# A change to a kernel

A Trainium2 kernel in raw Bass. Each change is traced through the code before it is run; then its result is given, and at the end why.

## The inputs

From the reference program:

~~~python
kernel_name = 'mk_adaln_d1_jaxref_r8_2db6c0'
_drawn_inputs = setup_inputs
def setup_inputs(seed: int=0):
    np.random.seed(seed)
    _w = jnp.asarray
    def _L0_attn_setup():
        import jax, jax.numpy as jnp
        import numpy as np
        BH = 32
        BW = 32
        key = jax.random.key(seed)
        k1, k2, k3, k4 = jax.random.split(key, 4)
        B, S, K, N = (2, 256, 512, 512)
        data = jax.random.normal(k1, (B, S, K), dtype=jnp.float32)
        weight = jax.random.normal(k2, (N, K), dtype=jnp.float32) * 0.02
        bias = jax.random.normal(k3, (N,), dtype=jnp.float32) * 0.02
        Nb, Kb = (N // BH, K // BW)
        block_on = jax.random.uniform(k4, (Nb, Kb)) < 0.3
        mask = jnp.repeat(jnp.repeat(block_on, BH, axis=0), BW, axis=1).astype(jnp.int32)
        return {'data': data, 'mask': mask, 'weight': weight, 'bias': bias}
    _L0_attn_in = _L0_attn_setup()
    def _L0_ffn_setup():
        import jax, jax.numpy as jnp
        import numpy as np
        DIM = 512
        HID = 1376
        R = 16
        SCALING = 32.0 / 16.0
        def _lora_linear(x, w, a, b):
            base = jnp.einsum('bsd,od->bso', x, w)
            low = jnp.einsum('bsr,or->bso', jnp.einsum('bsd,rd->bsr', x, a), b)
            return base + low * SCALING
        key = jax.random.key(seed)
        ks = jax.random.split(key, 10)
        s_in = 1.0 / np.sqrt(DIM)
        s_hid = 1.0 / np.sqrt(HID)
        return {'x': jax.random.normal(ks[0], (4, 256, DIM), jnp.float32), 'w1': jax.random.normal(ks[1], (HID, DIM), jnp.float32) * s_in, 'w3': jax.random.normal(ks[2], (HID, DIM), jnp.float32) * s_in, 'w2': jax.random.normal(ks[3], (DIM, HID), jnp.float32) * s_hid, 'lora_A1': jax.random.normal(ks[4], (R, DIM), jnp.float32) * s_in, 'lora_B1': jax.random.normal(ks[5], (HID, R), jnp.float32) * 0.02, 'lora_A3': jax.random.normal(ks[6], (R, DIM), jnp.float32) * s_in, 'lora_B3': jax.random.normal(ks[7], (HID, R), jnp.float32) * 0.02, 'lora_A2': jax.random.normal(ks[8], (R, HID), jnp.float32) * s_hid, 'lora_B2': jax.random.normal(ks[9], (DIM, R), jnp.float32) * 0.02}
    _L0_ffn_in = _L0_ffn_setup()
    _L0_c = _w((lambda *s: np.random.randn(*s).astype(np.float32) * 0.05)(2, 512))
    _L0_wmod = _w((lambda *s: np.random.randn(*s).astype(np.float32) * 0.05)(512, 6 * 512) * 512 ** (-0.5))
    _d = {'L0_attn_data': _L0_attn_in['data'], 'L0_attn_mask': _L0_attn_in['mask'], 'L0_attn_weight': _L0_attn_in['weight'], 'L0_attn_bias': _L0_attn_in['bias'], 'L0_ffn_w1': _L0_ffn_in['w1'], 'L0_ffn_w3': _L0_ffn_in['w3'], 'L0_ffn_w2': _L0_ffn_in['w2'], 'L0_ffn_lora_A1': _L0_ffn_in['lora_A1'], 'L0_ffn_lora_B1': _L0_ffn_in['lora_B1'], 'L0_ffn_lora_A3': _L0_ffn_in['lora_A3'], 'L0_ffn_lora_B3': _L0_ffn_in['lora_B3'], 'L0_ffn_lora_A2': _L0_ffn_in['lora_A2'], 'L0_ffn_lora_B2': _L0_ffn_in['lora_B2'], 'L0_c': _L0_c, 'L0_wmod': _L0_wmod}
    _x0 = _d['L0_attn_data']
    _d['L0_attn_data'] = jax.random.normal(jax.random.fold_in(jax.random.key(seed), 1), (2, 512, 512), dtype=_x0.dtype)
    del _x0
    return _d
def setup_inputs(seed=0):
    import zlib
    import numpy as np
    out = dict(_drawn_inputs(seed))
    spreads = {}
    factors = {'L0_attn_bias': 8.0}
    for name, (base, spread) in spreads.items():
        noise = np.random.default_rng([zlib.crc32(name.encode()), seed]).standard_normal(out[name].shape)
        drawn = base * np.exp(spread * noise) if base else spread * noise
        out[name] = jnp.asarray(drawn.astype(out[name].dtype))
    for name, factor in factors.items():
        out[name] = (out[name] * factor).astype(out[name].dtype)
    return out
~~~

## The kernel

This version passes the check below. Parts that the changes do not touch are left out, as marked.

~~~python
from contextlib import ExitStack
import numpy as np
import concourse.bass as bass
from concourse import mybir
P = 128
ALU = mybir.AluOpType
ACT = mybir.ActivationFunctionType
AX = mybir.AxisListType
F32 = mybir.dt.float32
F32R = mybir.dt.float32r
I32 = mybir.dt.int32
B, S, D, HID, R = 2, 512, 512, 1376, 16
# ... lines 13 to 16 left out
KT = D // P
T = S // P
TILES = B * T
NORMS = 2 * TILES
HT = -(-HID // P)
WIDTH = [min(P, HID - j * P) for j in range(HT)]
NB = D // BLOCK
HALF = D // 2
SLOTS = 4
WARM_MATMULS = 12
RANKS = 4 * R
QUAD = 32
SHIFT_A, SCALE_A, GATE_A, SHIFT_F, SCALE_F, GATE_F = range(6)
A2_COLS = -(-HT // 2) * P
LORA_B2, LORA_B13 = 0, 2 * D
LORA_A13 = LORA_B13 + HID
LORA_A2 = LORA_A13 + D
LORA_COLS = LORA_A2 + A2_COLS
LORA_CUTS = [(LORA_B13, LORA_B13 + 2 * P), (LORA_A13, LORA_A2 + P), (LORA_B13 + 2 * P, LORA_A13),
             (LORA_B2, LORA_B13), (LORA_A2 + P, LORA_COLS)]
LORA_A = (1, 4)
LORA_LATE = (2, 4)
def lora_start(n):
    return sum(hi - lo for i, (lo, hi) in enumerate(LORA_CUTS[0:n]) if (i in LORA_LATE) == (n in LORA_LATE))
LORA_RAW = lora_start(3) + 2 * D
# ... lines 42 to 49 stand in the diff
NORM_A, NORM_F = (0, 2), (1, 3)
X1_POOL = (0, 1)
# ... lines 52 to 54 left out
def piece_mid(s):
    return (1, 2) if s == 2 else None
def piece_late(s):
    return (0, 2) if s == 1 else (s, 2) if 2 <= s < HT else None
def pieces_up(s):
    return [(s + 1, 0), (s + 1, 1)] if s + 1 < HT else []
PIECES = [(0, 0), (0, 1)]
for step in range(HT):
    PIECES += pieces_up(step) + [p for p in (piece_mid(step), piece_late(step)) if p]
PIECE = {p: r for r, p in enumerate(PIECES)}
GATE_SLOT = PIECE[HT - 1, 0] % SLOTS
GATED_SLOTS = (PIECE[HT - 1, 1] % SLOTS, PIECE[HT - 2, 2] % SLOTS)
# ... lines 67 to 77 left out
SIDE = {job: n for n, job in enumerate(SIDE_JOBS)}
def build(nc, x, x_cols, mask, weight, bias, ffn, lora, c, wmod_ca, wmod_sa, wmod, identity, consts, out):
# ... lines 80 to 82 left out
    with ExitStack() as ctx:
        def sb(name, shape, dt=F32, at=ctx):
            return at.enter_context(nc.sbuf_tensor(name, shape, dt))
        def sem(name):
            return ctx.enter_context(nc.semaphore(name))
        xt = sb("xt", [P, B, T, D])
        ht_hi = [sb(f"ht_hi{b}", [P, KT, S], F32R) for b in range(B)]
        ht_lo = [sb(f"ht_lo{b}", [P, KT, S], F32R) for b in range(B)]
        work = sb("work", [P, T, D])
        raw = sb("raw", [P, SLOTS, D])
        g = sb("g", [P, S])
        g_hi = [sb(f"g_hi{n}", [P, S], F32R) for n in range(2)]
        g_lo = [sb(f"g_lo{n}", [P, S], F32R) for n in range(2)]
# ... lines 96 to 102 stand in the diff
        total = sb("total", [P, T])
        moments = sb("moments", [P, 4, T, 2])
# ... lines 105 to 111 stand in the diff
                up_lo.append(sb(f"w13_lo{j}", [P, KT, 2, WIDTH[j]], F32R, at))
                down_hi.append(sb(f"w2_hi{j}", [P, D], F32R, at))
                down_lo.append(sb(f"w2_lo{j}", [P, D], F32R, at))
        up_hi, up_lo, down_hi, down_lo = [], [], [], []
        weight_tiles(range(1), ctx)
        with ExitStack() as early:
            wa_hi, wa_lo = [None] * B, [None] * B
            for b in (1, 0):
                wa_hi[b] = sb(f"wa_hi{b}", [P, KT, D], F32R, early)
                wa_lo[b] = sb(f"wa_lo{b}", [P, KT, D], F32R, early)
            ca_sb = sb("ca_sb", [P, KT, KT, P], at=early)
            sa_sb = sb("sa_sb", [P, KT, D], at=early)
            uv_parts = sb("uv_parts", [P, D], F32R, early)
            norm_rows = sb("norm_rows", [P, S], F32R, early)
            wmod_sb = sb("wmod_sb", [P, KT, 4 * D], at=early)
            wa = sb("wa", [P, KT, D], at=early)
            mask_sb = sb("mask_sb", [P, KT, D], I32, at=early)
            mask_part = sb("mask_part", [P, KT * NB], at=early)
            block_on = sb("block_on", [P, KT * NB], at=early)
            ct = sb("ct", [P, KT + 1, B + 1], at=early)
            silu_c = sb("silu_c", [P, KT, QUAD], at=early)
            uv_cols = sb("uv_cols", [P, KT, QUAD], at=early)
            norm_cols = sb("norm_cols", [P, T * (P + QUAD)], F32R, early)
# ... lines 135 to 140 stand in the diff
            ident = sb("ident", [P, P], at=early)
        weight_tiles(range(1, HT), ctx)
        gate_row_b = raw[:, GATE_SLOT]
# ... lines 144 to 150 stand in the diff
        up_a = ctx.enter_context(nc.psum_tensor("up_a", [P, S], F32))
        up_b = ctx.enter_context(nc.psum_tensor("up_b", [P, S], F32))
        side = [ctx.enter_context(nc.psum_tensor(f"side{n}", [P, 512], F32)) for n in range(2)]
# ... lines 154 to 160 left out
        x_loaded = [[sem(f"x_loaded{b}_{t}") for t in range(T)] for b in range(B)]
        xc_loaded = [[sem(f"xc_loaded{b}_{k}") for k in range(KT)] for b in range(B)]
# ... lines 163 to 169 left out
        lora_loaded = [sem(f"lora_loaded{n}") for n in range(len(LORA_CUTS))]
        raw_loaded = [sem(f"raw_loaded{n}") for n in range(SLOTS)]
        warm_ready = sem("warm_ready")
        silu_c_cleared = sem("silu_c_cleared")
        silu_c_ready = sem("silu_c_ready")
# ... lines 175 to 181 stand in the diff
        mask_out = sem("mask_out")
        block_on_ready = sem("block_on_ready")
# ... lines 184 to 217 left out
        gate_high_ready = sem("gate_high_ready")
        gate_parts_ready = sem("gate_parts_ready")
        gate_spread = sem("gate_spread")
# ... lines 221 to 237 left out
        low_by_dve = sem("low_by_dve")
        attn_out = sem("attn_out")
# ... lines 240 to 246 stand in the diff
        w_ready = sem("w_ready")
        down_summed = sem("down_summed")
# ... lines 249 to 262 left out
        def f32(ap):
            return ap.bitcast(F32)
# ... lines 265 to 271 left out
        def x_chunk(b, k):
            return (work, raw)[b][:, k]
        def scale_col(b, k):
            return uv_cols[:, k, 2 * b:2 * b + 1]
        def weight_parts(r):
            j, n = PIECES[r]
            if n < 2:
                half = slice(n * KT // 2, (n + 1) * KT // 2)
                src = raw[:, r % SLOTS, 0:KT * WIDTH[j]].rearrange("p (k m n) -> p k m n", k=KT // 2, m=2)
                return src, up_hi[j][:, half], up_lo[j][:, half]
            return raw[0:WIDTH[j], r % SLOTS], down_hi[j][0:WIDTH[j]], down_lo[j][0:WIDTH[j]]
        def gated(j):
            return raw[0:WIDTH[j], GATED_SLOTS[j % 2]]
        def gated_at(s):
            i = s - HT
            return {1: (1, 2)}.get(i, (i + 1,) if 2 <= i < HT - 1 else ())
        def lora_place(n):
            start, (lo, hi) = lora_start(n), LORA_CUTS[n]
# ... lines 290 to 293 left out
        def merge_bank(r):
            return (up_a, up_b)[r] if r < FIRST_MERGES else side[SIDE[("merge", r)] % 2]
# ... lines 296 to 308 left out
        def load_gates(queue, n, b):
            dst = (gate_row, gate_row_b)[b] if n else gate_row_a[b]
# ... lines 311 to 317 left out
        def _(sp):
# ... lines 319 to 352 left out
            for r in range(3 * HT):
# ... lines 354 to 361 left out
                if r >= SLOTS:
                    sp.wait_ge(w_ready, r - SLOTS + 1)
                else:
                    sp.wait_ge(x_low_ready[1], r + 1)
                sp.dma_start(raw[:, r % SLOTS], ffn[r]).then_inc(raw_loaded[r % SLOTS], 16)
            for b in range(B):
                sp.wait_ge(gates_ready, 2)
                if b:
                    sp.wait_ge(w_ready, PIECE[HT - 1, 0] + 1)
# ... lines 371 to 376 left out
        def _(pool):
# ... lines 378 to 399 left out
            def x_low(k):
                pool.wait_ge(x_high_ready[1], k + 1)
                nc.gpsimd.tensor_tensor(ht_lo[1][:, k], x_chunk(1, k), f32(ht_hi[1][:, k]), ALU.subtract
                                        ).then_inc(x_low_ready[1], 1)
            def low(t):
                pool.wait_ge(high_ready, KT + t + 1)
                src = work[:, t].rearrange("p (k s) -> p k s", k=KT)
# ... lines 407 to 424 stand in the diff
                nc.gpsimd.tensor_tensor(xt[:, 0, t], mid[t], xt[:, 0, t], ALU.add).then_inc(x1_by_pool, 1)
            def add_x2(n):
# ... lines 427 to 431 left out
            x_low(1)
            root(NORM_A[0], slice(0, T))
# ... lines 434 to 460 stand in the diff
                    add_x2(n)
        @block.scalar
        def _(act):
# ... lines 464 to 471 left out
            def ca_evacuate(k):
# ... lines 473 to 475 left out
                nc.scalar.activation(mod_rows[:, 0:P], up_b[:, 0:P], ACT.Copy).then_inc(ca_rows_ready, 1)
            def sa_evacuate():
                act.wait_ge(sa_out, 1)
                act.wait_ge(ca_cols_out, KT)
                nc.scalar.activation(mod_rows[:, 0:P], up_b[:, 0:P], ACT.Copy).then_inc(sa_rows_ready, 1)
            def mod_evacuate():
                act.wait_ge(mod_out, 1)
                act.wait_ge(gates_ready, 1)
                nc.scalar.activation(mod_rows[:], up_b[:, 0:HALF], ACT.Copy).then_inc(mod_rows_ready, 1)
            def x_high(b, k):
                act.wait_ge(xc_loaded[b][k], 16)
                nc.scalar.activation(ht_hi[b][:, k], x_chunk(b, k), ACT.Copy).then_inc(x_high_ready[b], 1)
# ... lines 488 to 498 left out
            def means():
                i = NORM_A[1]
                act.wait_ge(summed, T)
                nc.scalar.activation(total[:], total[:], ACT.Copy, scale=-1.0 / D).then_inc(summed, 1)
                act.wait_ge(summed, T + 1)
                nc.scalar.activation(moments[:, i, :, 0], total[:], ACT.Copy, scale=-1.0).then_inc(moments_ready[i], 1)
# ... lines 505 to 525 left out
            def norm_rows_evacuate(b):
# ... lines 527 to 529 left out
                nc.scalar.activation(norm_rows[0:TILE_ROWS], moments_bank(b)[0:TILE_ROWS], ACT.Copy
                                     ).then_inc(norm_rows_ready, 1)
            def uv_high():
                act.wait_ge(uv_selected, 1)
                nc.scalar.activation(uv_parts[:], up_a[:], ACT.Copy).then_inc(uv_high_ready, 1)
            def gate_abs(n):
                act.wait_ge(gate_out, n + 1)
                act.wait_ge(*((cols_out, 1) if n else (sa_cols_out, 1)))
                nc.scalar.activation(mod_rows[:, 0:P], gate_bank(n)[:, 0:P], ACT.Abs, scale=2.0
# ... lines 539 to 545 stand in the diff
                act.wait_ge(attn_out, T)
                nc.scalar.activation(ht_hi[0][:, q], turn_bank(q)[:], ACT.Identity, bias=shift[:, q, 0:1],
                                     scale=one_plus[:, q, 0:1]).then_inc(high_ready, 1)
# ... lines 549 to 553 left out
            def modulate_tile(t):
                act.wait_ge(turned, KT + t + 1)
                act.wait_ge(cols_ready, 1)
                src = side[SIDE[("turn", t)] % 2]
                for k in range(KT):
                    last = nc.scalar.activation(
                        work[:, t, k * P:(k + 1) * P], src[:, k * P:(k + 1) * P], ACT.Identity,
                        bias=shift[:, k, 1:2], scale=one_plus[:, k, 1:2])
                last.then_inc(h_by_act, 1)
                act.wait_ge(*h_done(KT + t))
                act.wait_ge(attn_out, TILES)
                nc.scalar.activation(ht_hi[1][:, :, t * P:(t + 1) * P], work[:, t].rearrange("p (k s) -> p k s", k=KT),
                                     ACT.Copy).then_inc(high_ready, 1)
# ... lines 567 to 570 left out
            def weight_high(r):
                act.wait_ge(merged, r + 1)
                src, dst, _ = weight_parts(r)
                nc.scalar.activation(dst, src, ACT.Copy).then_inc(w_high_ready, 1)
            def gated_high(j):
                act.wait_ge(down_scaled, j + 1)
                nc.scalar.activation(down_hi[j][0:WIDTH[j]], gated(j), ACT.Copy).then_inc(gated_high_ready, 1)
            def lora_high(n):
                lo, hi = LORA_CUTS[n]
                act.wait_ge(lora_loaded[n], 16)
                nc.scalar.activation(parts[:, lo:hi], lora_place(n), ACT.Copy).then_inc(parts_high_ready, 1)
            ca_evacuate(0)
            act.dma_start(const[:], consts).then_inc(const_loaded, 16)
# ... lines 584 to 603 left out
            act.wait_ge(gate_spread, 1)
            nc.scalar.activation(gate_row_a[0], up_b[:], ACT.Copy).then_inc(gate_copied, 1)
# ... lines 606 to 623 left out
            for s in range(B * HT):
# ... lines 625 to 638 left out
                nc.scalar.activation(g_hi[s % 2][0:w], g[0:w], ACT.Copy).then_inc(g_high_ready, 1)
# ... lines 640 to 650 left out
        def _(dve):
# ... lines 652 to 657 left out
            def moment(i, n, src):
                if n >= 2:
                    dve.wait_ge(moments_ready[i], n - 1)
                nc.vector.bn_stats(stats[:, i, n % 2], src).then_inc(stats_ready[i], 1)
# ... lines 662 to 666 left out
            def norm(b, n, t):
                i = NORM_F[b]
                dve.wait_ge(rstd_ready[i], n + 1)
                nc.vector.tensor_scalar(work[:, t], xt[:, b, t], moments[:, i, n, 0:1], rstd[:, i, n:n + 1],
                                        ALU.subtract, ALU.mult).then_inc(normed, 1)
            def centres():
                dve.wait_ge(rstd_ready[NORM_F[0]], 2)
                nc.vector.scalar_tensor_tensor(centre[:], moments[:, NORM_F[0], 0:2, 0], -1.0, rstd[:, NORM_F[0], 0:2],
                                               ALU.mult, ALU.mult).then_inc(centre_ready, 2)
            def norm_parts(b):
# ... lines 677 to 680 left out
                if b:
                    nc.vector.tensor_scalar(variance, variance, 1.0 / D, None, ALU.mult).then_inc(sums_scaled, 1)
# ... lines 683 to 697 left out
            def whole(q):
                dve.wait_ge(high_ready, q + 1)
                nc.vector.tensor_scalar(hbuf[:, q % 2], turn_bank(q)[:], one_plus[:, q, 0:1], shift[:, q, 0:1],
                                        ALU.mult, ALU.add).then_inc(h_by_dve, 1)
# ... lines 702 to 705 left out
            def x_first():
                dve.wait_ge(xc_loaded[0][0], 16)
                nc.vector.tensor_copy(ht_hi[0][:, 0], x_chunk(0, 0)).then_inc(x_first_ready, 1)
# ... lines 709 to 718 left out
            def columns_f():
                dve.wait_ge(cols_out, 1)
                src = up_b[:, 0:HALF].rearrange("p (c v h b) -> p v h c b", c=2, v=2, h=2)
# ... lines 722 to 729 left out
            def mask_weight(k):
# ... lines 731 to 737 left out
                nc.vector.tensor_tensor(tile, tile, block_on[:, blocks].unsqueeze(2).broadcast_to([P, NB, BLOCK]),
                                        ALU.mult).then_inc(wa_masked, 1)
            def masked_weight_low(b, k):
                dve.wait_ge(wa_high_ready[b], k + 1)
                nc.vector.scalar_tensor_tensor(wa_lo[b][:, k], wa[:, k], scale_col(b, k), f32(wa_hi[b][:, k]),
                                               ALU.mult, ALU.subtract).then_inc(wa_low_ready[b], 1)
# ... lines 744 to 747 left out
            def uv_split():
                dve.wait_ge(uv_high_ready, 1)
                dve.wait_ge(const_loaded, 16)
                nc.vector.scalar_tensor_tensor(uv_parts[:], f32(uv_parts[:]), const[:, KEEP_UV:KEEP_UV + 1],
                                               up_a[:], ALU.mult, ALU.add).then_inc(uv_ready, 1)
            def gates_of(n):
                dst = (gates_a, gates_f)[n]
                dve.wait_ge(gate_abs_ready, n + 1)
                nc.vector.tensor_scalar(dst[:], gate_bank(n)[:, 0:P], 0.0, -0.5, ALU.is_ge, ALU.add
                                        ).then_inc(gate_sign_ready, 1)
                dve.wait_ge(gate_sign_ready, n + 1)
                nc.vector.scalar_tensor_tensor(dst[:], mod_rows[:, 0:P], 2 * GATE_MIN, dst[:], ALU.max, ALU.mult
# ... lines 760 to 766 stand in the diff
                keep = KEEP_A if n in LORA_A else KEEP_B
                dve.wait_ge(parts_high_ready, n + 1)
                dve.wait_ge(const_loaded, 16)
                nc.vector.scalar_tensor_tensor(parts[:, lo:hi], f32(parts[:, lo:hi]), const[:, keep:keep + 1],
                                               lora_place(n), ALU.mult, ALU.add).then_inc(parts_ready, 1)
            def attn_gate(b, i):
# ... lines 773 to 780 left out
                nc.vector.scalar_tensor_tensor(mid[b * T + t], attn[b][t][:], rstd[:, NORM_A[b], t:t + 1], gate_row_a[b],
                                               ALU.mult, ALU.mult).then_inc(attn_gated, 1)
# ... lines 783 to 786 left out
            def merge(r):
                src, _, _ = weight_parts(r)
                j, n = PIECES[r]
                rows = WIDTH[j] if n == 2 else P
                cols = D if n == 2 else KT * WIDTH[j]
                dve.wait_ge(raw_loaded[r % SLOTS], 16 * (r // SLOTS + 1))
                dve.wait_ge(merge_out, r + 1)
                w = raw[0:rows, r % SLOTS, 0:cols]
                nc.vector.scalar_tensor_tensor(w, merge_bank(r)[0:rows, 0:cols], SCALING, w,
                                               ALU.mult, ALU.add).then_inc(merged, 1)
            def weight_low(r):
                src, high, low_part = weight_parts(r)
                dve.wait_ge(w_high_ready, r + 1)
                nc.vector.tensor_tensor(low_part, src, f32(high), ALU.subtract).then_inc(w_ready, 1)
            def gate_weights(j):
# ... lines 802 to 807 left out
                nc.vector.tensor_tensor(gated(j), gated(j), gate_row_b[0:w], ALU.mult).then_inc(down_scaled, 1)
# ... lines 809 to 813 left out
            def down_end(n):
# ... lines 815 to 820 left out
                nc.vector.tensor_tensor(work[:, t], acc[t][:], gate_row[:], ALU.mult).then_inc(down_gated, 1)
# ... lines 822 to 843 left out
            moment_a(0, 2)
            moment_a(0, 3)
# ... lines 846 to 853 stand in the diff
            gate_split()
            masked_weight_low(1, 3)
# ... lines 856 to 885 left out
            for s in range(B * HT):
# ... lines 887 to 904 left out
                nc.vector.tensor_tensor(g[0:w], up_b[0:w], g[0:w], ALU.mult).then_inc(g_ready, 1)
# ... lines 906 to 937 left out
        def _(pe):
            def free_side(job):
                n = SIDE[job]
                if n < 2:
                    pe.wait_ge(*h_done(2 + n))
                else:
                    kind, index = SIDE_JOBS[n - 2]
                    if kind == "gate":
                        pe.wait_ge(gates_ready, 2)
                    elif kind == "turn":
                        pe.wait_ge(*h_done(KT + index))
                    else:
                        pe.wait_ge(merged, index + 1)
                return side[n % 2]
            def turn(q):
# ... lines 953 to 958 left out
                dst = turn_bank(q)
                for t in range(T):
                    last = nc.tensor.transpose(dst[:, t * P:(t + 1) * P], work[:, t, q * P:(q + 1) * P], ident[:])
                last.then_inc(turned, 1)
            def turn_tile(t):
                dst = free_side(("turn", t))
                pe.wait_ge(normed, 2 + t + 1)
                for k in range(KT):
                    last = nc.tensor.transpose(dst[:, k * P:(k + 1) * P], work[:, t, k * P:(k + 1) * P], ident[:])
                last.then_inc(turned, 1)
            def rows_ca(k):
# ... lines 970 to 972 left out
                for i in range(KT):
                    last = nc.tensor.matmul(up_b[i * QUAD:(i + 1) * QUAD, 0:P], silu_c[:, i], ca_sb[:, k, i],
                                            start=True, stop=True)
                last.then_inc(ca_out, 1)
# ... lines 977 to 982 left out
            def rows_sa():
                pe.wait_ge(sa_loaded, 16)
                pe.wait_ge(ca_rows_ready, KT)
                for k in range(KT):
                    for q in range(KT):
                        last = nc.tensor.matmul(up_b[q * QUAD:(q + 1) * QUAD, 0:P], silu_c[:, k],
                                                sa_sb[:, k, q * P:(q + 1) * P], start=(k == 0), stop=(k == KT - 1))
                last.then_inc(sa_out, 1)
# ... lines 991 to 994 left out
            def uv():
# ... lines 996 to 998 left out
                for k in range(KT):
                    last = nc.tensor.matmul(up_a[k * QUAD:(k + 1) * QUAD], uv_cols[:, k], wa[:, k],
                                            start=True, stop=True)
                last.then_inc(uv_out, 1)
# ... lines 1003 to 1007 left out
            def turn_moments(b):
# ... lines 1009 to 1012 left out
                dst = moments_bank(b)
                for t in range(T):
                    last = nc.tensor.transpose(dst[0:TILE_ROWS, t * P:(t + 1) * P],
                                               f32(norm_cols[:, t * P:t * P + TILE_ROWS]), ident[:])
                last.then_inc(norm_rows_out, 1)
            def mod_rows_f():
                pe.wait_ge(wmod_f_loaded, 16)
                pe.wait_ge(gate_copied, 1)
                for k in range(KT):
                    for q in range(4):
                        at = ((SHIFT_F, SCALE_F)[q // 2] - GATE_A) * D + q % 2 * HALF
                        last = nc.tensor.matmul(up_b[q * QUAD:(q + 1) * QUAD, 0:HALF], silu_c[:, k],
                                                wmod_sb[:, k, at:at + HALF], start=(k == 0), stop=(k == KT - 1))
                last.then_inc(mod_out, 1)
            def columns_f():
                pe.wait_ge(mod_rows_ready, 1)
                for c in range(2):
                    last = nc.tensor.transpose(up_b[:, c * P:(c + 1) * P], mod_rows[:, c * P:(c + 1) * P], ident[:])
                last.then_inc(cols_out, 1)
            def gate_rows(n):
                at = ((GATE_F if n else GATE_A) - GATE_A) * D
                dst = free_side(("gate", 1)) if n else up_b
# ... lines 1035 to 1039 left out
                for k in range(KT):
                    for q in range(KT):
                        last = nc.tensor.matmul(dst[q * QUAD:(q + 1) * QUAD, 0:P], silu_c[:, k],
                                                wmod_sb[:, k, at + q * P:at + (q + 1) * P],
                                                start=(k == 0), stop=(k == KT - 1))
# ... lines 1045 to 1056 stand in the diff
                pe.wait_ge(mask_summed, k + 1)
                if k:
# ... lines 1059 to 1061 left out
            def attend(b, k, m, tiles):
# ... lines 1063 to 1065 left out
                elif m == 1:
# ... lines 1067 to 1069 left out
                h, w = ((ht_hi, wa_hi), (ht_hi, wa_lo), (ht_lo, wa_hi))[m]
# ... lines 1071 to 1075 left out
            def attend_end(b):
                pe.wait_ge(norm_rows_ready, b + 1)
                pe.wait_ge(uv_ready, 1)
                for t in ORDER:
                    rows = slice(t * QUAD, t * QUAD + ALL_ROWS)
                    nc.tensor.matmul(attn[b][t][:], norm_rows[rows, t * P:(t + 1) * P], uv_parts[rows],
                                     start=False, stop=True).then_inc(attn_out, 1)
            def merge(r):
                j, n = PIECES[r]
                w = WIDTH[j]
                if r == 0:
                    pe.wait_ge(uv_ready, 1)
                elif r == 1:
                    pe.wait_ge(cols_ready, 1)
                else:
# ... lines 1091 to 1101 stand in the diff
                    last = nc.tensor.matmul(dst[0:w], parts[:, at:at + w], parts[:, b2:b2 + D], start=True, stop=True)
                last.then_inc(merge_out, 1)
            def up_high(s, n, dst):
                b, j = divmod(s, HT)
                w = WIDTH[j]
                pe.wait_ge(w_high_ready, PIECE[j, 1] + 1)
                for m, w_part in enumerate((up_hi, up_lo)):
                    if m == 1:
                        pe.wait_ge(w_ready, PIECE[j, 1] + 1)
                    for k in range(KT):
                        if s == 0 and m == 0:
                            pe.wait_ge(high_ready, k + 1)
                        nc.tensor.matmul(dst[0:w], w_part[j][:, k, n], ht_hi[b][:, k],
                                         start=(m == 0 and k == 0), stop=False)
            def up_rest(s, n, dst, signal):
                b, j = divmod(s, HT)
                w = WIDTH[j]
                for k in range(KT):
                    if s == 0:
                        pe.wait_ge(low_by_dve, k + 1)
                    last = nc.tensor.matmul(dst[0:w], up_hi[j][:, k, n], ht_lo[b][:, k],
                                            start=False, stop=(k == KT - 1))
                last.then_inc(signal, 1)
            def up(s, n, dst, signal):
                up_high(s, n, dst)
                up_rest(s, n, dst, signal)
            def down(s, t):
                b, j = divmod(s, HT)
                w = WIDTH[j]
                pe.wait_ge(g_low_ready, s + 1)
                pe.wait_ge(*((gated_ready, j + 1) if b else (w_ready, PIECE[j, 2] + 1)))
# ... lines 1133 to 1137 left out
                last = nc.tensor.matmul(acc[t][:], lo, down_hi[j][0:w], start=False, stop=(j == HT - 1))
                if j == HT - 1:
                    last.then_inc(down_out, 1)
            def warm(count):
                for _ in range(count):
# ... lines 1143 to 1187 left out
            mod_rows_f()
            for m in range(1, 3):
                attend(1, 1, m, last_two)
            attend(1, 2, 0, last_two)
            columns_f()
            pe.wait_ge(parts_ready, 2)
            merge(0)
            for m in range(1, 3):
                attend(1, 2, m, last_two)
            attend(1, 3, 0, last_two)
            merge(1)
            attend(1, 3, 1, last_two)
            turn_moments(1)
            for q in range(KT):
                turn(q)
            attend(1, 3, 2, last_two)
            attend_end(1)
            for s in range(B * HT):
# ... lines 1206 to 1209 left out
                if s:
                    up(s, 0, up_a, h1_out)
                else:
                    up_high(0, 0, up_a)
                    pe.wait_ge(*h_done(1))
                    up_high(0, 1, up_b)
                    up_rest(0, 0, up_a, h1_out)
                for at in pieces_up(s):
                    merge(PIECE[at])
                if s == 2:
                    for t in range(T):
                        down(0, t)
                    merge(PIECE[piece_mid(s)])
                if s:
                    pe.wait_ge(g_ready, s)
                    up(s, 1, up_b, h3_out)
                else:
                    up_rest(0, 1, up_b, h3_out)
                if s == 0:
                    gate_rows(1)
                elif s == 1:
                    merge(PIECE[piece_late(s)])
                else:
                    for t in range(T):
                        down(s - 1, t)
                        if t == 1 and piece_late(s):
                            merge(PIECE[piece_late(s)])
                if s in STEP_TURN:
                    turn_tile(STEP_TURN[s])
            for t in range(T):
                down(B * HT - 1, t)
def launch_inputs(x, mask, weight, bias, w1, w3, w2, a1, b1, a3, b3, a2, b2, c, wmod):
    def by_feature(m):
        return m.reshape(KT, P, -1).transpose(1, 0, 2)
    ffn = np.zeros((3 * HT, P, D), np.float32)
    for j, w in enumerate(WIDTH):
        both = np.stack([by_feature(up[j * P:j * P + w].T) for up in (w1, w3)], axis=2)
        for n in range(2):
            ffn[PIECE[j, n], :, 0:KT * w] = both.reshape(P, 2, KT * w)[:, n]
        ffn[PIECE[j, 2], 0:w] = w2[:, j * P:j * P + w].T
    def stack(rows):
        return np.tile(rows, (RANKS // R, 1))
    lora = np.zeros((P, LORA_COLS), np.float32)
    for n, (a, b) in enumerate(((a1, b1), (a3, b3))):
        rows = slice(n * RANKS, (n + 1) * RANKS)
        lora[rows, LORA_B13:LORA_B13 + HID] = stack(b.T)
        lora[rows, LORA_A13:LORA_A13 + D] = stack(a)
        lora[rows, LORA_B2 + n * D:LORA_B2 + (n + 1) * D] = stack(b2.T)
    for j, w in enumerate(WIDTH):
        at = LORA_A2 + (j // 2) * P
        lora[(j % 2) * RANKS:(j % 2 + 1) * RANKS, at:at + w] = stack(a2[:, j * P:j * P + w])
    p = np.arange(P)
# ... lines 1262 to 1269 stand in the diff
    for t in range(T):
        for r in range(ALL_ROWS):
            b, row = r // ROWS, t * QUAD + r
            consts[row, KEEP_UV] = -float(r % 3 == 1)
            for q in range(KT):
                consts[q * QUAD + 2 * b + r % ROWS // 3, UV_SELECT + row] = 1.0 if r % ROWS // 3 else -1.0
    select = np.zeros((P, 1, B + 1), np.float32)
    for q in range(KT):
        for b in range(B):
            select[q * QUAD + b, 0, b] = 1.0
    return {
        "x": x.reshape(B * S, D),
        "x_cols": x.reshape(B, P, T, KT, P).transpose(0, 4, 3, 2, 1).reshape(B, P, KT, S),
        "mask": by_feature(mask.T),
        "weight": by_feature(weight.T),
# ... lines 1285 to 1311 left out
~~~

## The check

Each version is built for the chip and then run in the instruction-level simulator with its race detector on. The run must end, and the outputs must be finite and agree with the reference within bounds. A version can fail by a data race, a semaphore race, a deadlock, NaN or inf, wrong values, a read of memory that it has not written, or a refusal by the build. The simulator fills memory that was never written with NaN and refuses most reads of bytes that still belong to an earlier tile.

## Change 1, to the kernel above

~~~diff
--- before.py
+++ after.py
@@ -42,8 +42,8 @@
 ROWS = 6
 SELECT, UV_SELECT = 0, KT
 KEEP_B = UV_SELECT + P
-KEEP_A, KEEP_UV, KEEP_GATE, HALF_ON = KEEP_B + 1, KEEP_B + 2, KEEP_B + 3, KEEP_B + 4
-CONST_COLS = HALF_ON + 2
+KEEP_A, KEEP_UV, KEEP_GATE = KEEP_B + 1, KEEP_B + 2, KEEP_B + 3
+CONST_COLS = KEEP_GATE + 1
 ALL_ROWS = B * ROWS
 TILE_ROWS = (T - 1) * QUAD + ALL_ROWS
 ORDER = (2, 3, 0, 1)
@@ -96,7 +96,6 @@
         gate_row = sb("gate_row", [P, D])
         gates_f = sb("gates_f", [P, P])
         parts = sb("parts", [P, LORA_COLS], F32R)
-        b13 = sb("b13", [P, 2, P], F32R)
         shift = sb("shift", [P, KT, B])
         one_plus = sb("one_plus", [P, KT, B])
         stats = sb("stats", [P, 4, 2, 6])
@@ -105,7 +104,6 @@
         rstd = sb("rstd", [P, 4, T])
         exponent = sb("exponent", [P, T])
         centre = sb("centre", [P, 2])
-        half_on = sb("half_on", [P, 2])
         def weight_tiles(js, at):
             for j in js:
                 up_hi.append(sb(f"w13_hi{j}", [P, KT, 2, WIDTH[j]], F32R, at))
@@ -135,6 +133,7 @@
             mod_rows = sb("mod_rows", [P, HALF], at=early)
             block_ones = sb("block_ones", [P, P], at=early)
             hbuf = sb("hbuf", [P, 2, S], at=early)
+            gate_parts = sb("gate_parts", [P, P], F32R, early)
             select = sb("select", [P, KT], F32R, early)
             const = sb("const", [P, CONST_COLS], at=early)
             lora_raw = sb("lora_raw", [P, LORA_RAW], at=early)
@@ -144,7 +143,6 @@
         bias_sb = gate_row
         uv_rows = g
         gates_a = block_ones
-        gate_parts = b13[:, 0]
         mid = [wa[:, t] for t in range(T)] * B
         gate_row_a = [mask_sb[:, b].bitcast(F32) for b in range(B)]
         acc = [ctx.enter_context(nc.psum_tensor(f"acc{t}", [P, D], F32)) for t in range(T)]
@@ -175,7 +173,7 @@
         bias_cleared = sem("bias_cleared")
         uv_cols_cleared = sem("uv_cols_cleared")
         norm_cols_cleared = sem("norm_cols_cleared")
-        half_on_ready = sem("half_on_ready")
+        select_ready = sem("select_ready")
         parts_high_ready = sem("parts_high_ready")
         parts_ready = sem("parts_ready")
         mask_summed = sem("mask_summed")
@@ -240,7 +238,6 @@
         attn_gated = sem("attn_gated")
         x1_by_pool = sem("x1_by_pool")
         x1_by_dve = sem("x1_by_dve")
-        b13_ready = sem("b13_ready")
         merge_out = sem("merge_out")
         merged = sem("merged")
         w_high_ready = sem("w_high_ready")
@@ -407,18 +404,6 @@
                 tile = (slice(None), slice(None), slice(t * P, (t + 1) * P))
                 nc.gpsimd.tensor_tensor(ht_lo[1][tile], src, f32(ht_hi[1][tile]), ALU.subtract
                                         ).then_inc(low_by_pool, 1)
-            def spread(j):
-                w = WIDTH[j]
-                pool.wait_ge(parts_ready, 1 if j < 2 else 3)
-                pool.wait_ge(half_on_ready, 1)
-                if j == 0:
-                    pool.wait_ge(gate_spread, 1)
-                else:
-                    pool.wait_ge(merge_out, PIECE[j - 1, 1] + 1)
-                for n in range(2):
-                    nc.gpsimd.tensor_scalar(b13[:, n, 0:w],
-                                            f32(parts[:, LORA_B13 + j * P:LORA_B13 + j * P + w]),
-                                            half_on[:, n:n + 1], None, ALU.mult).then_inc(b13_ready, 1)
             def add_x1(i):
                 pool.wait_ge(attn_gated, i + 1)
                 t = ORDER[i]
@@ -434,27 +419,16 @@
             pool.wait_ge(gates_ready, 1)
             x_low(2)
             x_low(3)
-            spread(0)
             for i in X1_POOL:
                 add_x1(i)
             root(NORM_A[1], slice(0, T))
             root(NORM_F[0], slice(0, 2))
             root(NORM_F[0], slice(2, T))
-            spread(1)
-            spread(2)
-            spread(3)
-            spread(4)
-            spread(5)
             root(NORM_F[1], slice(0, 2))
-            spread(6)
             root(NORM_F[1], slice(2, T))
-            spread(7)
             low(0)
-            spread(8)
             low(1)
-            spread(9)
             low(2)
-            spread(10)
             low(3)
             for n in range(TILES):
                 if n in X2_POOL:
@@ -539,7 +513,7 @@
                                      ).then_inc(gate_abs_ready, 1)
             def gate_high():
                 act.wait_ge(gates_ready, 1)
-                nc.scalar.activation(gate_parts, gates_a[:], ACT.Copy).then_inc(gate_high_ready, 1)
+                nc.scalar.activation(gate_parts[:], gates_a[:], ACT.Copy).then_inc(gate_high_ready, 1)
             def high(q):
                 act.wait_ge(turned, q + 1)
                 act.wait_ge(cols_ready, 1)
@@ -760,7 +734,7 @@
                                                ).then_inc(gates_ready, 1)
             def gate_split():
                 dve.wait_ge(gate_high_ready, 1)
-                nc.vector.scalar_tensor_tensor(gate_parts, f32(gate_parts), const[:, KEEP_GATE:KEEP_GATE + 1],
+                nc.vector.scalar_tensor_tensor(gate_parts[:], f32(gate_parts[:]), const[:, KEEP_GATE:KEEP_GATE + 1],
                                                gates_a[:], ALU.mult, ALU.add).then_inc(gate_parts_ready, 1)
             def lora_part(n):
                 lo, hi = LORA_CUTS[n]
@@ -846,8 +820,7 @@
             columns_sa()
             masked_weight_low(1, 2)
             dve.wait_ge(const_loaded, 16)
-            nc.vector.tensor_copy(select[:], const[:, SELECT:SELECT + KT])
-            nc.vector.tensor_copy(half_on[:], const[:, HALF_ON:HALF_ON + 2]).then_inc(half_on_ready, 1)
+            nc.vector.tensor_copy(select[:], const[:, SELECT:SELECT + KT]).then_inc(select_ready, 1)
             norm_parts(0)
             uv_sum()
             gates_of(0)
@@ -1045,12 +1018,12 @@
                 last.then_inc(gate_out, 1)
             def spread_gate():
                 pe.wait_ge(gate_parts_ready, 1)
-                pe.wait_ge(half_on_ready, 1)
+                pe.wait_ge(select_ready, 1)
                 pe.wait_ge(norm_rows_ready, 1)
                 for q in range(KT):
                     last = nc.tensor.matmul(up_b[:, q * P:(q + 1) * P],
                                             select[:, q:q + 1].broadcast_to([P, P]),
-                                            gate_parts, start=True, stop=True)
+                                            gate_parts[:], start=True, stop=True)
                 last.then_inc(gate_spread, 1)
             def mask_blocks(k):
                 blocks = slice(k * NB, (k + 1) * NB)
@@ -1091,11 +1064,13 @@
                     free_side(("merge", r))
                 dst = merge_bank(r)
                 if n < 2:
-                    pe.wait_ge(b13_ready, 2 * (j + 1))
+                    pe.wait_ge(parts_ready, 2 if j < 2 else 3)
                     for k in range(KT // 2):
-                        at = LORA_A13 + (n * KT // 2 + k) * P
-                        last = nc.tensor.matmul(dst[:, k * 2 * w:(k + 1) * 2 * w], parts[:, at:at + P],
-                                                b13[:, :, 0:w], start=True, stop=True)
+                        at, b = LORA_A13 + (n * KT // 2 + k) * P, LORA_B13 + j * P
+                        for h in range(2):
+                            rows = slice(h * RANKS, (h + 1) * RANKS)
+                            last = nc.tensor.matmul(dst[:, (2 * k + h) * w:(2 * k + h + 1) * w], parts[rows, at:at + P],
+                                                    parts[rows, b:b + w], start=True, stop=True)
                 else:
                     pe.wait_ge(parts_ready, 4 if j < 2 else len(LORA_CUTS))
                     at, b2 = LORA_A2 + (j // 2) * P, LORA_B2 + j % 2 * D
@@ -1262,8 +1237,6 @@
     consts = np.zeros((P, CONST_COLS), np.float32)
     consts[:, KEEP_B] = -(p // (2 * R) % 2)
     consts[:, KEEP_A] = -(p // R % 2)
-    for n in range(2):
-        consts[:, HALF_ON + n] = p // RANKS == n
     for q in range(KT):
         consts[[q * QUAD, q * QUAD + B], SELECT + q] = 1.0
         consts[q * QUAD + B, KEEP_GATE] = -1.0
~~~

### Trace

1. The hunks in order.
   - Constants: `HALF_ON` goes and `CONST_COLS` becomes `KEEP_GATE + 1`.
   - SBUF: `b13` (1024 B) and `half_on` (8 B) go. `gate_parts` becomes an own `early` buffer of 512 B between `hbuf` and `select`, and its alias onto `b13[:, 0]` goes.
   - Semaphores: `half_on_ready` becomes `select_ready`, and `b13_ready` goes.
   - Pool: `spread(j)` and its eleven calls go.
   - ACT and DVE: `gate_high` and `gate_split` use `gate_parts[:]`. The `half_on` copy goes, and the `select` copy carries the increment.
   - PE: `spread_gate` waits for `select_ready`. `merge` for `n < 2` waits for `parts_ready` and issues two matmuls of 64 rows per `k` where it issued one of 128.
   - Host: the `HALF_ON` columns go.

2. Constants. `KEEP_B = 4 + 128 = 132`, so `KEEP_A`, `KEEP_UV` and `KEEP_GATE` are 133, 134 and 135, and `CONST_COLS` is 136 where it was 138. The host array and the SBUF tile both take `CONST_COLS`. The printed uses of `const` are columns up to 135. This closes on `KEEP_GATE + 1`.

3. Space and overlay. Does moving `gate_parts` into `early` place a live buffer under a late weight tile? The persistent part shrinks by 1032 B before padding, and `early` grows by 512 - 8 = 504 B, so the top does not rise.
   - With `NB = 16`, implied by the 32-wide mask blocks, the buffers up to and including `hbuf` end near offset 112188 in `early`.
   - Tiles 1 to 9 take 9 × 12288 = 110592 B. `w13_hi10` then spans 110592 to 113664, and `w2_lo10` ends at 120832.
   - `gate_parts` (112188 to 112700), `select` and `const` (to about 113260) lie under `w13_hi10`. `select` and nearly all of `const` lay there before.
   - `LORA_RAW` is 256 + 640 + 1024 = 1920 columns, 7680 B, so `lora_raw` runs to about 120940. `ident` then starts past the weight tiles.
   - Tile 10 is first written after the merges of `PIECE[10, 0]`, issued in step 9. `spread_gate`, the last reader of `gate_parts`, precedes `gate_copied`, for which `mod_rows_f` waits before step 0.
   The overlay holds.

4. `gate_parts` contents. ACT writes it after `gates_ready` reaches 1 and increments `gate_high_ready`. DVE waits `gate_high_ready, 1`, rewrites it and increments `gate_parts_ready`. PE waits `gate_parts_ready, 1`. The dtype is F32R over `[P, P]`, as the alias was. Each read has a writer under that name.

5. `select_ready`. The old increment sat on the second copy and the new one sits on the `select` copy itself. PE waits for 1, and no printed line still waits for `half_on_ready`. This ordering is more direct than before.

6. Pool removal. `spread` waited for `parts_ready`, `half_on_ready`, `gate_spread` and `merge_out`. Does a remaining Pool call lean on those? `low(t)` has its own `pool.wait_ge(high_ready, KT + t + 1)`. That increment comes from `modulate_tile`, which first waits `attn_out, TILES`, so the PE reads of `ht_lo[1]` in `attend` are over. `add_x1` starts with `pool.wait_ge(attn_gated, i + 1)`. The body of `root` is left out. No printed consumer of `b13_ready` remains, so no wait is stranded.

7. Data waits in `merge`. `LORA_CUTS[0]` covers B13 columns for j = 0 and 1, cut 1 covers all of A13, and cut 2 covers the rest of B13. The new wait is 2 for `j < 2`, else 3. For r = 0 that is B13[0:128] with A13, both ready at 2. For j = 5, B13 columns 640 to 768 are ready at 3. For j = 10, w = 96 gives columns 1280 to 1376, also in cut 2. `parts_ready` is incremented by DVE on the finished split. The waits are sufficient.

8. Values. The host puts a1, b1 in rows 0:64 and a3, b3 in rows 64:128. The old operand held B13 multiplied by 1 on its own half and by 0 on the other. The new slices `rows = slice(h * RANKS, (h + 1) * RANKS)` sum exactly the nonzero rows. Output columns `(2*k + h)*w` for w = 128 are 0, 128, 256 and 384, the `(k m n)` order of `weight_parts`. For w = 96 they are 0, 96, 192 and 288. Every output is complete in one matmul, so the bits that `start=True` clears are never needed by a neighbour. In issue order the numbers agree.

9. Legality. The operands start at partitions 0 and 64, which are permitted row tile starts. Both operands are F32R from the same partitions, and the output is 128 partitions inside one 2 KiB bank. Nothing here gives the build a ground to refuse.

10. The row tiles. What orders the two matmuls of one `k`? For r = 0, `dst` is `up_a`:
    - k = 0, h = 0: rows 0:64, columns 0:128 of `up_a`, partitions 0:128.
    - k = 0, h = 1: rows 64:128, columns 128:256 of the same bank, the same four quadrants.
    - k = 1: rows 0:64 and then 64:128, columns 256:384 and 384:512.
    The sole increment is `last.then_inc(merge_out, 1)`, and no wait stands between the four. The Trainium skill's TensorE page has matmuls on different row groups run at once, with starts about 4 ns apart. 128 columns take over 50 ns, so they overlap.

11. Does in-order completion or the disjointness of the columns save it? The Trainium skill's PSUM page says that two TensorE writes from different row tiles of one tiling mode into one bank × quadrant raise `PSUM_COLLISION` at four or more fp32 columns per matmul, and that software must synchronise them. Completion in program order does not separate writes in flight, and a different address in the bank still collides. The widths here are 128 and 96 columns.

12. Compare the neighbours. The old `merge` read `parts[:, at:at + P]` and `b13[:, :, 0:w]`, the full 128 rows, so all its matmuls shared every row group. The `n == 2` branch still reads `parts[:, ...]` whole, with zero rows for the other half. `attend_end` does use row tiles, but each `t` writes its own `attn[b][t]`. `rows_ca` varies column tiles with full rows. Only the changed branch puts two row tiles of one tiling mode into one bank with nothing between them.

13. Other trips. r = 1 does the same in `up_b`, r = 3 and later `n < 2` pieces in a `side` bank, and the last pair (j = 10, w = 96) also. The first occurrence is `merge(0)`, reached on every schedule after `pe.wait_ge(parts_ready, 2)`.

14. Weighing. Space, waits, contents and in-order arithmetic hold. The one fault is the unordered pair of row-tile writes into `up_a` at the first merge, a PSUM bank conflict. The remaining doubt is whether the race detector follows row tiles within TensorE. The forecast is a data race at `merge(0)`.

Verdict before the run: it fails with a data race (chance of passing: 20 in 100).

### Result

The version failed with a data race.

~~~text
PsumBankConflict: PSUM bank conflict (core 0): PE WRITE(up_a) and the earlier PE WRITE(up_a) both use PSUM bank 4, partitions 0-31, and nothing orders them: the earlier instruction is PE instruction #196 and engine PE is only synchronized with PE instructions through #187. PSUM collision: two Tensor Engine matmuls from different row tiles (stationary operands at SBUF partitions 0 and 64, tiling mode 64x128) write the same PSUM bank quadrant (partitions 0-127 and 0-127) without ordering. The PE array runs different row tiles of one tiling mode concurrently; on trn2 this is NRT error 1004 (PSUM_COLLISION) at 4 or more fp32 columns per matmul and silently wrong sums at 1-2 columns.
Prior Instruction I-1559 :  PE Matmult wait:S[parts_ready]>=2 out=[dt.float32@up_a_set:[[512, 128], [1, 128]]] in=[dt.float32r@parts_set+1024:[[3680, 64], [1, 128]], dt.float32r@parts_set+2400:[[3680, 64], [1, 128]]] start_tensor_calc=True stop_tensor_calc=True tile_size=(64, 128) tile_position=(0, 0) 
Current Instruction I-1560 :  PE Matmult out=[dt.float32@up_a_set+128:[[512, 128], [1, 128]]] in=[dt.float32r@parts_set+236544:[[3680, 64], [1, 128]], dt.float32r@parts_set+237920:[[3680, 64], [1, 128]]] start_tensor_calc=True stop_tensor_calc=True tile_size=(64, 128) tile_position=(64, 0) 
~~~

## Trying a fix

Steps 10 and 11 found this fault. I-1559 and I-1560 are the `k = 0` pair of `merge(0)`: stationary rows 0 and 64, both writing `up_a`, bank 4. A PE wait can separate the halves; grouping each half over `k` needs only one per merge.

~~~diff
--- before.py
+++ after.py
@@ -239,4 +239,5 @@
         x1_by_pool = sem("x1_by_pool")
         x1_by_dve = sem("x1_by_dve")
+        half_merged = sem("half_merged")
         merge_out = sem("merge_out")
         merged = sem("merged")
@@ -1066,10 +1067,14 @@
                 if n < 2:
                     pe.wait_ge(parts_ready, 2 if j < 2 else 3)
-                    for k in range(KT // 2):
-                        at, b = LORA_A13 + (n * KT // 2 + k) * P, LORA_B13 + j * P
-                        for h in range(2):
-                            rows = slice(h * RANKS, (h + 1) * RANKS)
+                    for h in range(2):
+                        rows = slice(h * RANKS, (h + 1) * RANKS)
+                        if h:
+                            pe.wait_ge(half_merged, 2 * j + n + 1)
+                        for k in range(KT // 2):
+                            at, b = LORA_A13 + (n * KT // 2 + k) * P, LORA_B13 + j * P
                             last = nc.tensor.matmul(dst[:, (2 * k + h) * w:(2 * k + h + 1) * w], parts[rows, at:at + P],
                                                     parts[rows, b:b + w], start=True, stop=True)
+                        if h == 0:
+                            last.then_inc(half_merged, 1)
                 else:
                     pe.wait_ge(parts_ready, 4 if j < 2 else len(LORA_CUTS))
~~~

Each merge issues both matmuls of rows 0:64, waits for the second to complete, then issues rows 64:128. Pieces with `n < 2` are merged in order, so the count is `2 * j + n + 1`, from 1 to 22. The new semaphore takes the place of `b13_ready`. Columns and values are unchanged. The remaining risk is an ordering that the removed Pool waits gave to left-out lines, which seems small. Chance of passing: 86 in 100.

The patched version passed the check.

The pass bears out the cause: with one PE wait on `half_merged` between the two row tiles, no bank conflict is left at any merge. The patch cures the fault and keeps the change's single `parts` operand, with `b13` and `spread` gone. It gives up the overlap of the two row tiles within each `n < 2` merge. No ordering lost with the Pool waits showed up. The patched version was not run on a chip.

## Why change 1 failed

The rule is in the message and on the Trainium skill's PSUM page: TensorE writes from different row tiles of one tiling mode to one bank and quadrant need an order between them, disjoint columns or not. Before the change each matmul contracted all 128 rows against the half-zeroed `b13`, so a merge had a single row tile. A chip would be harmed: the page measured error 1004 at four or more fp32 columns, and these matmuls have 128 or 96 (this kernel was not run on a chip).

The trace in hindsight. Steps 10 and 11 decided it, with the right pair, bank and rule.

Step 13 leaves out r = 2 in "r = 3 and later `n < 2` pieces": `PIECES` continues with (1, 0) and (1, 1), so the pieces in a `side` bank begin at r = 2.

Step 3 is false in "nearly all of `const` lay there before": by its own offsets the old `const` took 552 B, about 112204 to 112756, wholly within 110592 to 113664.

Step 3 also takes `NB = 16` from a left-out `BLOCK`. The first result settles the doubt of step 14: the detector follows row tiles within PE. The patched version's pass shows that this conflict hid no second fault that the check can see.

To carry over. When a full-height matmul is split into matmuls over separate row slices, check that matmuls from different row tiles of one tiling mode either write no common quadrant of one PSUM bank or have between them an explicit drain or a wait for the earlier one's completion; disjoint columns do not suffice.
